# A change to a kernel

A Trainium2 kernel in raw Bass. Each change is traced through the code before it is run; then its result is given, and at the end why.

## The inputs

From the reference program:

~~~python
kernel_name = 'mk_decoder_preln_d2_seqx_r8_1dfb91'
~~~

The reference program's inputs, by name, type and shape:

~~~text
x: float32 [8, 128, 128]
ctx_1024: float32 [8, 128, 128]
mask_Bx1xSxS2_ik1: int32 [8, 1, 128, 128]
L0_attn_W_in: float32 [128, 128]
L0_attn_W_val: float32 [128, 128]
L0_attn_W_q: float32 [128, 128]
L0_attn_W_mix: float32 [4, 128]
L0_attn_W_rout: float32 [128, 128]
L0_attn_W_up: float32 [128, 128]
L0_attn_W_gate: float32 [128, 128]
L0_attn_W_down: float32 [128, 128]
L0_attn_logit_decay: float32 [4, 32]
L0_attn_initial_state: float32 [4, 32]
L0_xattn_Wq: float32 [128, 128]
L0_xattn_bq: float32 [128]
L0_xattn_Wk: float32 [128, 128]
L0_xattn_bk: float32 [128]
L0_xattn_Wv: float32 [128, 128]
L0_xattn_bv: float32 [128]
L0_xattn_Wo: float32 [128, 128]
L0_xattn_bo: float32 [128]
L0_ffn_router_w: float32 [16, 128]
L0_ffn_bias: float32 [16]
L0_ffn_gate_w: float32 [16, 128, 128]
L0_ffn_up_w: float32 [16, 128, 128]
L0_ffn_down_w: float32 [16, 128, 128]
L0_ffn_sh_gate_w: float32 [128, 256]
L0_ffn_sh_up_w: float32 [128, 256]
L0_ffn_sh_down_w: float32 [256, 128]
L1_attn_lt_w_in: float32 [384, 128]
L1_attn_lt_b_in: float32 [384]
L1_attn_lt_w_out: float32 [128, 128]
L1_attn_lt_b_out: float32 [128]
L1_attn_st_w_in: float32 [384, 128]
L1_attn_st_b_in: float32 [384]
L1_attn_st_w_out: float32 [128, 128]
L1_attn_st_b_out: float32 [128]
L1_attn_protos: float32 [8, 128]
L1_attn_fus_w: float32 [128, 256]
L1_attn_fus_b: float32 [128]
L1_ffn_centroids: float32 [8, 128]
L1_ffn_W1: float32 [8, 128, 512]
L1_ffn_b1: float32 [8, 512]
L1_ffn_W2: float32 [8, 512, 128]
L1_ffn_b2: float32 [8, 128]
~~~

## The kernel

This version passes the check below. Parts that the changes do not touch are left out, as marked.

~~~python
from contextlib import ExitStack
import concourse.bass as bass
from concourse import mybir
F32 = mybir.dt.float32
F16 = mybir.dt.float16
BF16 = mybir.dt.bfloat16
I32 = mybir.dt.int32
ALU = mybir.AluOpType
ACT = mybir.ActivationFunctionType
X = mybir.AxisListType.X
B, S, D = 8, 128, 128
H, HD = 16, 8
G, J = 4, 4
SLOT = 32
SPLIT_ROWS = 24
BITS = 6
MAX_SCALE = 256.0
BIG = float(2 ** 100)
EPS = 1e-5
LN_STEPS = 2
NS = 4
E0, E0ALL = 16, 18
E1, FC1 = 8, 4
HALF = 4
DEPTH = 3
SEGS = 8
PAD = 8
SENTINEL, TAKEN = -3e38, 3e38
class Pair:
    def __init__(self, kind, i, n, norm):
        self.kind, self.i, self.n, self.norm = kind, i, n, norm
def one(ap):
    return ap.rearrange("p a n -> p (a n)")
def program(nc, A, out):
    ctx = ExitStack()
    with ctx:
        def sb(name, shape, dt=F32):
            return ctx.enter_context(nc.sbuf_tensor(name, shape, dt))
        def pb(name, cols):
            return ctx.enter_context(nc.psum_tensor(name, [128, cols], F32))
        def sem(name):
            return ctx.enter_context(nc.semaphore(name))
# ... lines 43 to 52 left out
        ident_h = sb("ident_h", [128, 128], F16)
# ... lines 54 to 71 left out
        local_gate = sb("local_gate", [128, B * S])
        states = sb("states", [128, B * S])
# ... lines 74 to 145 left out
        sc = [pb("sc0", 1024), pb("sc1", 1024)]
        bk4, bk5, bk6, bk7 = (pb(f"bk{n}", 512) for n in (4, 5, 6, 7))
        bk7h = bk7[:, :].bitcast(F16)
        bank_a, bank_b = sc[0][:, 0:512], sc[0][:, 512:1024]
        bank_c, bank_d = sc[1][:, 0:512], sc[1][:, 512:1024]
        GATE = (bank_a, bank_b, bk6[:, :])
        UP = (bank_c, bank_d, bk7[:, :])
        AV, SUMS = bk6[:, 0:128], bk6[:, 128:256]
# ... lines 154 to 161 left out
        ln_stats, ln_step, xn_done, xnT_ps, xnT_sb, x_done, x_end = (
            sem(n) for n in ("ln_stats", "ln_step", "xn_done", "xnT_ps", "xnT_sb", "x_done", "x_end"))
# ... lines 164 to 169 left out
        u_hi, u_lo, u_stack_ps, u_qkT, u_s, u_max, u_mhi, u_m, u_qm_ps, u_qmT = (
            sem("u_" + n) for n in ("hi", "lo", "stack_ps", "qkT", "s", "max", "mhi", "m", "qm_ps", "qmT"))
# ... lines 172 to 185 left out
        XN_B, XN_C, XN_D, XN_F = 8, 16, 24, 40
        XT_B, XT_C, XT_D, XT_F = 2, 6, 8, 12
        LN_B, LN_C, LN_D, LN_F = 2, 6, 8, 16
        X_HI = {LN_C: 0, LN_F: 2}
        XN_OF = {LN_C: XN_C, LN_F: XN_F}
        XT_OF = {LN_C: XT_C, LN_F: XT_F}
        UNITS_D = 8
        KIND = {"cross": 0, "long": 0, "segment": 1, "given": 2}
        OUT_B = 4
        OUT_D = 6
        def cross(i):
            return Pair("cross", i, 2 * i, i)
        def long(j):
            return Pair("long", j, UNITS_D + 4 * j, j)
        def segment(j):
            return Pair("segment", j, UNITS_D + 2 + 4 * j, None)
        def given(j):
            return Pair("given", j, UNITS_D + 2 * B + 2 * j, B // 2 + j)
        def slot_of(p):
            return 2 if p.kind == "given" and p.i % 2 == 0 else 0
        def place(n):
            return (n % 2, n // 2) if n < 4 else (n // 2, n % 2)
        def last_of_half(n):
            return max((m for m in range(n) if place(m)[1] == place(n)[1]), default=None)
        def stacks_of(p):
            return (q_seg, k_seg, SPLIT_ROWS + BITS) if p.kind == "segment" else (q_stack, k_stack, SPLIT_ROWS)
        def parts(p, s):
            if p.kind == "given":
                return xn[:, slot_of(p) + s, :], ctx_tok[:, p.i % 2, s, :], ctx_tok[:, p.i % 2, s, :]
            return qkv[:, s, 0:D], qkv[:, s, D:2 * D], qkv[:, s, 2 * D:]
        def attention_b(stage):
            n = B // 2
            for t in range(n + 2):
                stage(cross(t) if t < n else None, cross(t - 1) if 0 <= t - 1 < n else None,
                      cross(t - 2) if t >= 2 else None, nxt=cross(t + 1) if t + 1 < n else None,
                      ahead=LN_C if t == n else None, last=LN_C if t == n + 1 else None)
# ... lines 222 to 232 left out
        B_QK, B_V, B_O = 0, 512, 640
        B_LT, B_ST, B_STO, B_FUS = 768, 1152, 1536, 1664
        def seq(b):
            return one(x_all[:, bass.ds(b, 1), :]) if not isinstance(b, int) else x_all[:, b, :]
# ... lines 237 to 264 left out
            def load_pair(i):
                sp.dma_start(ctx_tok[:, i % 2, :, :], A["ctx"][i]).then_inc(ld_ctx[i % 2], 16)
                sp.dma_start(mask_in[:, i % 2, :, :], A["mask"][i]).then_inc(ld_mask[i % 2], 16)
# ... lines 268 to 285 left out
        def _(pool):
            def rsqrt(group, count, at=0):
                var = ln_var[:, 0:count]
                pool.wait_ge(ln_stats, 2 * group + 2)
                pool.sem_inc(wait_held_p, 1)
                pool.tensor_scalar(var, mv[:, at:at + count, 1], EPS, None, ALU.add).then_inc(ln_step, 1)
                pool.wait_ge(ln_step, LN_STEPS * group + 1)
                pool.tensor_tensor(rstd[:, at:at + count], var, minus_half[:, 0:count], ALU.pow).then_inc(ln_step, 1)
                pool.wait_ge(ln_step, LN_STEPS * group + 2)
            pool.memset(minus_half[:, :], -0.5)
# ... lines 296 to 315 left out
            def weights_low(e, slot):
                pool.wait_ge(c_whi, e + 1)
                pool.tensor_tensor(w0_lo[:, slot, :], w0[:, slot, :], w0_hi[:, slot, :], ALU.subtract)\
                    .then_inc(c_wlo, 1)
            def weights1_low(e, slot):
                pool.wait_ge(f_whi, e + 1)
                pool.tensor_tensor(w1_lo[:, slot, :], w1[:, slot, 0:1024], w1_hi[:, slot, :], ALU.subtract)\
                    .then_inc(f_wlo, 1)
# ... lines 324 to 357 left out
            def segment_rows(p):
                pool.wait_ge(d_bits_m, p.i + 1)
                for k, stack in enumerate((q_seg, k_seg)):
                    for s in range(2):
                        row = stack[:, s, :].rearrange("p (h c) -> p h c", c=SLOT)[:, :, SPLIT_ROWS:SPLIT_ROWS + BITS]
                        op = pool.tensor_copy(row, seg_bits[:, s:s + 1, k * BITS:(k + 1) * BITS]
                                             .to_broadcast([128, H, BITS]))
                op.then_inc(d_bits, 1)
            def split_low(r, s):
                q_all, k_all, _ = stacks_of(r)
                qq, kk, _ = parts(r, s)
                qs = q_all[:, s, :].rearrange("p (h c) -> p h c", c=SLOT)
                ks = k_all[:, s, :].rearrange("p (h c) -> p h c", c=SLOT)
                pool.wait_ge(u_hi, r.n + s + 1)
                pool.tensor_tensor(qs[:, :, 16:24], heads(qq), qs[:, :, 0:8], ALU.subtract)
                pool.tensor_tensor(ks[:, :, 8:16], heads(kk), ks[:, :, 0:8], ALU.subtract).then_inc(u_lo, 1)
# ... lines 374 to 402 left out
            def gated_low(n, k):
                pool.wait_ge(c_ghi, n + 1)
                pool.tensor_tensor(gated_lo[:, k % DEPTH, :], gated[:, k % DEPTH, :], gated_hi[:, k % DEPTH, :],
                                   ALU.subtract).then_inc(c_glo, 1)
# ... lines 407 to 429 left out
        def _(act):
            def evac_xT(dst, src, count):
                act.wait_ge(xnT_ps, count)
                act.activation(dst, src, ACT.Copy).then_inc(xnT_sb, 1)
            def evac_parts(ffn, h):
                t, bank = slice(h * 512, (h + 1) * 512), (bk5, bk4)[h][:, :]
                evac_xT(xnT_all[:, t], bank, XT_OF[ffn] + h + 1)
                act.activation(xT_hi[:, t], bank, ACT.Copy).then_inc(x_hi, 1)
            evac_xT(xnT_all[:, 0:512], bk4[:, :], 1)
            evac_xT(xnT_all[:, 512:1024], bk5[:, :], 2)
# ... lines 440 to 446 left out
            for k, (dst, banks) in enumerate(((cand, (bank_c, bank_d)), (local_gate, (bk4[:, :], bk5[:, :])))):
                for h in range(2):
                    act.wait_ge(a_proj, 3 + 2 * k + h)
                    act.activation(dst[:, h * 512:(h + 1) * 512], banks[h], ACT.Silu).then_inc(a_silu, 1)
            for h in range(2):
                act.wait_ge(a_qs, h + 1)
                act.activation(wg[:, h * 512:(h + 1) * 512], wg[:, h * 512:(h + 1) * 512], ACT.Silu)\
                   .then_inc(a_rs, 1)
            def weights_high(e, count, slot):
                act.wait_ge(ld_w0[slot], 16 * count)
                if not (isinstance(e, int) and e < DEPTH):
                    act.wait_ge(c_y, 2 * e - 4 if not isinstance(e, int) else
                                1 + max(n for n in range(2 * E0ALL) if place(n)[0] == e - DEPTH))
                act.activation(w0_hi[:, slot, :], w0[:, slot, :], ACT.Copy).then_inc(c_whi, 1)
            def weights1_high(e, count, slot):
                act.wait_ge(ld_w1[slot], 16 * count)
                if not (isinstance(e, int) and e < 2):
                    act.wait_ge(f_y, 2 * e - 2)
                act.activation(w1_hi[:, slot, :], w1[:, slot, 0:1024], ACT.Copy).then_inc(f_whi, 1)
            def exp(n, half):
                act.wait_ge(u_st, 2 * n + 2 - half)
                act.activation(probs[:, n % 2, half, :], sc[half][:, :], ACT.Exp, scale=HD ** -0.5).then_inc(u_exp, 1)
            def values_in(r, s):
                if r.n >= 2:
                    act.wait_ge(u_vpad, r.n - 1 + s)
                act.wait_ge(v_ps, r.n + s + 1)
                act.activation(qkv[:, s, 2 * D:], bk6[:, 384:512], ACT.Copy).then_inc(v_sb, 1)
            def inputs(r, s):
                act.wait_ge(u_vpad, r.n - 1 + s)
                act.wait_ge(qk_ps, r.n + s + 1)
                act.activation(qkv[:, s, :], bk5[:, 0:384], ACT.Copy).then_inc(qkv_sb, 1)
            def stacks(n, s):
                act.wait_ge(u_stack_ps, n + 1)
                act.activation(qkT[:, s, :, :].rearrange("p a b -> p (a b)"), bk7h, ACT.Copy).then_inc(u_qkT, 1)
            def stacks_m(n, s):
                act.wait_ge(u_qm_ps, n + 1)
                act.activation(qmT[:, s, :, :].rearrange("p a b -> p (a b)"), bk7h[:, 0:512], ACT.Copy)\
                   .then_inc(u_qmT, 1)
            def stage(r, p, q, nxt=None, late=None, ahead=None, last=None):
                if q:
                    exp(q.n + 1, 1)
                if r and r.kind in ("cross", "long"):
                    evac_xT(xnT[:, :], bk5[:, 0:256], (XT_B if r.kind == "cross" else XT_D) + r.i + 1)
                if q:
                    exp(q.n + 1, 0)
                if r and r.kind == "cross":
                    values_in(r, 0)
                if late:
                    act.wait_ge(d_shT_ps, late.i + 1)
                    act.activation(shortT[:, :, :].rearrange("p s t -> p (s t)"), bk4[:, 0:256], ACT.Copy)\
                       .then_inc(d_shT, 1)
                if p:
                    stacks(p.n + 1, 1)
                if r and r.kind in ("long", "segment"):
                    inputs(r, 0)
                if p:
                    stacks_m(p.n, 0)
                    exp(p.n, 1)
                    exp(p.n, 0)
                if r:
                    if r.kind == "cross":
                        values_in(r, 1)
                    stacks(r.n, 0)
                    if r.kind in ("long", "segment"):
                        inputs(r, 1)
                if q and q.kind == "segment":
                    act.wait_ge(d_short_ps, q.i + 1)
                    act.activation(longT[:, :, :].rearrange("p s t -> p (s t)"), bk4[:, 0:256], ACT.Identity,
                                   bias=lt_bo[:, 0:1]).then_inc(d_long, 1)
                if p:
                    stacks_m(p.n + 1, 1)
                if r and r.kind == "cross" and r.i:
                    weights_high(r.i - 1, 1, r.i - 1)
                if ahead:
                    evac_parts(ahead, 0)
                if ahead == LN_F:
                    weights1_high(0, 1, 0)
                    weights1_high(1, 1, 1)
            attention_b(stage)
            evac_parts(LN_C, 1)
            act.wait_ge(r_low, 1)
            act.activation(sg[:, :, :], sg[:, :, :], ACT.Exp, scale=-1.0).then_inc(r_exp, 1)
            def silu(n, k):
                act.wait_ge(c_gu, n + 1)
                act.activation(silu_h[:, k % DEPTH, :], GATE[k % DEPTH], ACT.Silu).then_inc(c_silu, 1)
            def gated_high(n, k):
                act.wait_ge(c_act, n + 1)
                act.activation(gated_hi[:, k % DEPTH, :], gated[:, k % DEPTH, :], ACT.Copy).then_inc(c_ghi, 1)
# ... lines 535 to 555 left out
            def gelu(n, k):
                for fc in range(FC1):
                    act.wait_ge(f_h, 4 * n + fc + 1)
                    act.activation(hid[:, k % 2, fc, :], (bank_a, bank_b, bank_c, bank_d)[fc], ACT.Gelu,
                                   bias=w1[:, k // 2, 1024 + fc:1025 + fc]).then_inc(f_gelu, 1)
            def hidden_high(n, k):
                for fc in range(2, FC1):
                    act.wait_ge(f_gelu, 4 * n + fc + 1)
                    act.activation(hid_hi[:, k % 2, fc, :], hid[:, k % 2, fc, :], ACT.Copy).then_inc(f_hi_a, 1)
# ... lines 565 to 586 left out
        def _(pe):
            def transposes(dst, first, count, at=0):
                for k in range(count):
                    pe.wait_ge(xn_done, first + k + 1)
                    mm = pe.transpose(dst[:, k * 128:(k + 1) * 128], xn[:, at + k, :], ident[:, :])
                mm.then_inc(xnT_ps, 1)
            def add_bias(dst, at, width):
                pe.matmul(dst, ones_h[:, :], bias[:, at:at + width], start=True, stop=True)
            pe.wait_ge(ld_const, 48)
            transposes(bk4[:, :], 0, 4)
            transposes(bk5[:, :], 4, 4, at=4)
            pe.wait_ge(ld_wa, 32)
            W = {name: wa[:, k * D:(k + 1) * D] for k, name in
                 enumerate(("in", "val", "gate", "q", "up", "rout", "down"))}
            pe.wait_ge(xnT_sb, 2)
            for b in range(B):
                mm = pe.matmul(bk6[:, NS * b:NS * b + NS], xnT_all[:, b * S:(b + 1) * S], wa[:, 7 * D:],
                               start=True, stop=True)
            mm.then_inc(a_mix_ps, 1)
            def project(bank, name, h):
                pe.matmul(bank, W[name], xnT_all[:, h * 512:(h + 1) * 512], start=True, stop=True)\
                  .then_inc(a_proj, 1)
            for k, (bank, name) in enumerate(((bank_a, "in"), (bank_b, "in"), (bank_c, "val"), (bank_d, "val"),
                                              (bk4[:, :], "gate"), (bk5[:, :], "gate"))):
                project(bank, name, k % 2)
            pe.wait_ge(a_mix, 1)
            for b in range(B):
                mm = pe.transpose((bk6, bk7)[b // HALF][:, b % HALF * 128:b % HALF * 128 + 128],
                                  mix_rep[:, b, :], ident[:, :])
            mm.then_inc(a_mixT, 1)
            for h in range(2):
                pe.wait_ge(a_sig, h + 1)
                project((bank_a, bank_b)[h], "q", h)
                pe.wait_ge(a_silu, h + 1)
                project((bank_c, bank_d)[h], "up", h)
            for h in range(2):
                pe.wait_ge(a_silu, 3 + h)
                pe.wait_ge(a_upg, h + 1)
                pe.wait_ge(a_read, h + 1)
                for b in range(HALF):
                    t = slice(h * 512 + b * 128, h * 512 + b * 128 + 128)
                    dst = (bk4, sc[0])[h][:, b * 128:(b + 1) * 128]
                    pe.matmul(dst, states[:, t], W["rout"], start=True, stop=False)
                    mm = pe.matmul(dst, local_gate[:, t], W["down"], start=False, stop=True)
                mm.then_inc(a_out, 1)
            def stack_T(p, s):
                n = p.n + s
                pe.wait_ge(u_lo, n + 1)
                if n >= 2:
                    pe.wait_ge(u_qmT, n - 1)
                if s == 0 and p.kind == "segment":
                    pe.wait_ge(d_bits, p.i + 1)
                q_all, k_all, _ = stacks_of(p)
                for g in range(G):
                    pe.transpose(bk7h[:, g * 128:(g + 1) * 128], q_all[:, s, g * 128:(g + 1) * 128], ident_h[:, :])
                for g in range(G):
                    mm = pe.transpose(bk7h[:, 512 + g * 128:640 + g * 128], k_all[:, s, g * 128:(g + 1) * 128],
                                      ident_h[:, :])
                mm.then_inc(u_stack_ps, 1)
            def mask_pass(dst, mask, swap):
                wide = dst.rearrange("p (g q) -> p g q", g=G)
                if swap:
                    pe.matmul(wide, mask, ident_b[:, :].unsqueeze(1).to_broadcast([128, G, S]), start=True, stop=True)
                else:
                    pe.matmul(wide, ident_b[:, :], mask.unsqueeze(1).to_broadcast([128, G, S]), start=True, stop=True)
            def heads(p, s, half, rows, stationary, moving, swap):
                mask = p.kind == "given"
                if mask:
                    for jj in range(2):
                        mask_pass(sc[half][:, jj * 512:(jj + 1) * 512], mask_b[:, p.i % 2, s, :], swap)
                for g in range(G):
                    for jj in range(2):
                        r = slice(32 * (2 * half + jj), 32 * (2 * half + jj) + rows)
                        mm = pe.matmul(sc[half][:, jj * 512 + g * 128:jj * 512 + (g + 1) * 128],
                                       stationary(r, g), moving(r, g), start=not mask, stop=True,
                                       skip_group_check=mask)
                return mm
            def scores(p, s, half):
                n = p.n + s
                rows = SPLIT_ROWS + BITS if p.kind == "segment" else SPLIT_ROWS
                pe.wait_ge(u_qkT, n + 1)
                if p.kind == "given":
                    pe.wait_ge(e_mask, p.i + 1)
                if half == 0 and n >= 2:
                    pe.wait_ge(u_exp, 2 * n - 2)
                if half == 1 and n >= 1:
                    pe.wait_ge(u_exp, 2 * n - 1)
                heads(p, s, half, rows, lambda r, g: qkT[r, s, g, :], lambda r, g: qkT[r, s, 4 + g, :],
                      False).then_inc(u_s, 1)
            def scores_T(q, s, half, more):
                n = q.n + s
                pe.wait_ge(u_qmT, n + 1)
                if half == 0 and more:
                    pe.wait_ge(u_max, 2 * n + 3)
                heads(q, s, half, SLOT, lambda r, g: qkT[r, s, 4 + g, :], lambda r, g: qmT[r, s, g, :],
                      True).then_inc(u_st, 1)
            def stack_maxima(p, s, following):
                n, q_all = p.n + s, stacks_of(p)[0]
                pe.wait_ge(u_m, n + 1)
                if following:
                    pe.wait_ge(u_qkT, n + 2)
                for g in range(G):
                    mm = pe.transpose(bk7h[:, g * 128:(g + 1) * 128], q_all[:, s, g * 128:(g + 1) * 128],
                                      ident_h[:, :])
                mm.then_inc(u_qm_ps, 1)
            FROM_LAST = tuple(reversed(range(J)))
            def numerators(n, s, r):
                pe.wait_ge(u_vpad, n + 1)
                if n >= 1:
                    pe.wait_ge(u_norm, n)
                if r and r.kind == "cross":
                    pe.wait_ge(v_sb, r.n + 2 - s)
                for i in FROM_LAST:
                    if i % 2 == 1:
                        pe.wait_ge(u_exp, 2 * n + 2 - i // 2)
                    for g in range(G):
                        c = slice((i % 2 * G + g) * 128, (i % 2 * G + g + 1) * 128)
                        pe.matmul(AV[32 * g:32 * g + 32, :], v_pad[:, s, g, 32 * i:32 * i + 32],
                                  probs[:, s, i // 2, c], start=i == J - 1, stop=i == 0)
            def sums(n, s):
                for i in FROM_LAST:
                    for g in range(G):
                        c = slice((i % 2 * G + g) * 128, (i % 2 * G + g + 1) * 128)
                        mm = pe.matmul(SUMS[32 * g:32 * g + 32, :], ones_pad[:, 32 * i:32 * i + 32],
                                       probs[:, s, i // 2, c], start=i == J - 1, stop=i == 0)
                mm.then_inc(u_av, 1)
            def normed(r):
                if r.kind == "cross":
                    if r.i:
                        pe.wait_ge(rope_rd, r.n)
                    transposes(bk5[:, 0:256], XN_B + r.n, 2)
                else:
                    if r.i:
                        pe.wait_ge(qkv_sb, 4 * r.i)
                    transposes(bk5[:, 0:256], XN_D + 2 * r.norm, 2)
            def inputs(r, s, q):
                if r.kind == "cross":
                    pe.wait_ge(ld_ctx_t[r.i % 2], 16 * (r.i // 2) + 16)
                    pe.wait_ge(xnT_sb, XT_B + r.i + 1)
                    if s == 1:
                        pe.wait_ge(rope_rd, r.n + 1)
                    context = ctxT[:, r.i % 2, s, :]
                    add_bias(bk5[:, :], B_QK, 512)
                    out_q = bk5[:, :].rearrange("p (a b c) -> p a b c", a=2, b=2)
                    for k, lhs in enumerate((xnT[:, s * S:(s + 1) * S], context)):
                        mm = pe.matmul(out_q[:, :, k, :], lhs,
                                       wb[:, 2 * k * D:2 * (k + 1) * D].rearrange("p (a c) -> p a c", a=2),
                                       start=False, stop=True, skip_group_check=True)
                    mm.then_inc(qk_ps, 1)
                    if s == 1:
                        pe.wait_ge(v_sb, r.n + 1)
                    if q:
                        pe.wait_ge(u_norm, q.n + 1 + s)
                    add_bias(bk6[:, 384:512], B_V, 128)
                    pe.matmul(bk6[:, 384:512], context, wb[:, 4 * D:5 * D], start=False, stop=True,
                              skip_group_check=True).then_inc(v_ps, 1)
                elif r.kind in ("long", "segment"):
                    at, bias = (0, B_LT) if r.kind == "long" else (3, B_ST)
                    pe.wait_ge(xnT_sb, XT_D + r.i + 1)
                    if s == 1 or r.kind == "segment":
                        pe.wait_ge(qkv_sb, r.n + s - UNITS_D)
                    add_bias(bk5[:, 0:384], bias, 384)
                    pe.matmul(bk5[:, 0:384], xnT[:, s * S:(s + 1) * S], wd[:, at * D:(at + 3) * D],
                              start=False, stop=True, skip_group_check=True).then_inc(qk_ps, 1)
                    if s == 1 and r.kind == "long":
                        if r.i >= 1:
                            pe.wait_ge(d_lx, 9 * r.i - 3)
                        if r.i >= 2:
                            pe.wait_ge(x_done, OUT_D + r.i - 1)
                        for k in range(2):
                            mm = pe.matmul(bk4[:, 384 + 8 * k:392 + 8 * k], xnT[:, k * S:(k + 1) * S], wd[:, 10 * D:],
                                           start=True, stop=True)
                        mm.then_inc(d_seg_ps, 1)
            def segments(r):
                pe.wait_ge(d_onehot, r.i + 1)
                for s in range(2):
                    mm = pe.matmul(bk4[:, 400 + 8 * s:408 + 8 * s], ones_f[:, :], onehot[:, s, :],
                                   start=True, stop=True)
                mm.then_inc(d_cnt_ps, 1)
            def outputs(q):
                pe.wait_ge(u_norm, q.n + 2)
                if q.kind == "given":
                    pe.wait_ge(x_done, OUT_D + B // 2)
                    if q.i:
                        pe.wait_ge(x_end, q.i)
                    for s in range(2):
                        mm = pe.transpose(bk4[:, 256 + 128 * s:384 + 128 * s], aoT[:, 2, s, :], ident[:, :])
                    mm.then_inc(given_ps, 1)
                if q.kind == "cross":
                    pe.wait_ge(x_done, 2 + q.i)
                    for s in range(2):
                        dst = bk4[:, 256 + 128 * s:384 + 128 * s]
                        add_bias(dst, B_O, 128)
                        mm = pe.matmul(dst, aoT[:, 0, s, :], wb[:, 5 * D:], start=False, stop=True,
                                       skip_group_check=True)
                    mm.then_inc(o_ps, 1)
            def late_projections(late, r):
                pe.wait_ge(u_norm, late.n + 2)
                pe.wait_ge(x_done, OUT_D + late.i)
                if r.kind == "segment":
                    pe.wait_ge(d_lx, 9 * r.i + 6)
                pe.matmul(bk4[:, 0:256], wd[:, 6 * D:7 * D], aoT[:, 0, :, :].rearrange("p s t -> p (s t)"),
                          start=True, stop=True)
                for s in range(2):
                    dst = bk4[:, 256 + 128 * s:384 + 128 * s]
                    add_bias(dst, B_STO, 128)
                    mm = pe.matmul(dst, aoT[:, 1, s, :], wd[:, 7 * D:8 * D], start=False, stop=True,
                                   skip_group_check=True)
                mm.then_inc(d_short_ps, 1)
            def late_transposes(late):
                pe.wait_ge(d_short, late.i + 1)
                pe.wait_ge(d_long, late.i + 1)
                for s in range(2):
                    mm = pe.transpose(bk4[:, 128 * s:128 * s + 128], short[:, s, :], ident[:, :])
                mm.then_inc(d_shT_ps, 1)
            def late_fusion(late):
                pe.wait_ge(d_shT, late.i + 1)
                for s in range(2):
                    dst = bk4[:, 256 + 128 * s:384 + 128 * s]
                    add_bias(dst, B_FUS, 128)
                    pe.matmul(dst, longT[:, s, :], wd[:, 8 * D:9 * D], start=False, stop=False,
                              skip_group_check=True)
                    mm = pe.matmul(dst, shortT[:, s, :], wd[:, 9 * D:10 * D], start=False, stop=True,
                                   skip_group_check=True)
                mm.then_inc(o_ps, 1)
            def stage(r, p, q, nxt=None, late=None, ahead=None, last=None):
                if p:
                    scores(p, 0, 0)
                if q:
                    scores_T(q, 1, 1, p)
                if p:
                    stack_T(p, 1)
                if r and r.kind in ("cross", "long"):
                    normed(r)
                if late:
                    late_transposes(late)
                if q:
                    scores_T(q, 1, 0, p)
                if p:
                    scores(p, 0, 1)
                if r:
                    inputs(r, 0, q)
                    if r.kind == "segment":
                        segments(r)
                if q:
                    numerators(q.n + 1, 1, r)
                if p:
                    stack_maxima(p, 0, True)
                if q:
                    sums(q.n + 1, 1)
                if late:
                    late_fusion(late)
                if p:
                    scores(p, 1, 0)
                    scores_T(p, 0, 1, True)
                if r:
                    stack_T(r, 0)
                if p:
                    scores_T(p, 0, 0, True)
                    scores(p, 1, 1)
                if r:
                    inputs(r, 1, q)
                if q and q.kind == "segment":
                    late_projections(q, r)
                elif q and q.kind != "long":
                    outputs(q)
                if p:
                    numerators(p.n, 0, r)
                    stack_maxima(p, 1, r)
                    sums(p.n, 0)
                if ahead:
                    transposes(bk5[:, :], XN_OF[ahead], 4, at=4)
            pe.wait_ge(ready, 4)
            pe.wait_ge(made, 2)
            pe.wait_ge(ld_wb, 7 * 16)
            attention_b(stage)
            def logits(ffn, h, weights, width):
                pe.wait_ge(xnT_sb, XT_OF[ffn] + h + 1)
                for b in range(HALF * h, HALF * (h + 1)):
                    mm = pe.matmul(bk6[:, width * b:width * (b + 1)], xnT_all[:, b * S:(b + 1) * S], weights,
                                   start=True, stop=True)
                if h == 1:
                    mm.then_inc(r_ps, 1)
            def gate_up(e, n, k):
                slot, h = k // 2 % DEPTH, k % 2
                if isinstance(n, int):
                    e, h = place(n)
                    slot = e % DEPTH
                if h == 0:
                    pe.wait_ge(c_wlo, e + 1)
                t = slice(h * 512, (h + 1) * 512)
                for bank, c in ((GATE[k % DEPTH], slice(0, 128)), (UP[k % DEPTH], slice(128, 256))):
                    pe.matmul(bank, w0_hi[:, slot, c], xT_hi[:, t], start=True, stop=False)
                    pe.matmul(bank, w0_lo[:, slot, c], xT_hi[:, t], start=False, stop=False)
                    mm = pe.matmul(bank, w0_hi[:, slot, c], xT_lo[:, t], start=False, stop=True)
                mm.then_inc(c_gu, 1)
            def down(n, k):
                slot = place(n)[0] % DEPTH if isinstance(n, int) else k // 2 % DEPTH
                pe.wait_ge(c_ghi, n + 1)
                pe.wait_ge(c_glo, n + 1)
                if not (isinstance(n, int) and n < 2):
                    pe.wait_ge(c_acc, n - 1)
                for b in range(HALF):
                    t = slice(b * 128, (b + 1) * 128)
                    dst, g_hi, g_lo = (bk4, bk5)[k % 2][:, t], gated_hi[:, k % DEPTH, t], gated_lo[:, k % DEPTH, t]
                    pe.matmul(dst, g_hi, w0_hi[:, slot, 256:384], start=True, stop=False)
                    pe.matmul(dst, g_hi, w0_lo[:, slot, 256:384], start=False, stop=False)
                    mm = pe.matmul(dst, g_lo, w0_hi[:, slot, 256:384], start=False, stop=True)
                mm.then_inc(c_y, 1)
            pe.wait_ge(u_norm, UNITS_D)
# ... lines 897 to 899 left out
            gate_up(1, 1, 1)
            transposes(bk4[:, :], XN_C + 4, 4)
            logits(LN_C, 1, r_w[:, 0:E0], E0)
            pe.wait_ge(x_lo, 2)
            pe.wait_ge(r_low, 1)
            gate_up(0, 2, 2)
            for k in range(2 * DEPTH):
                down(k, k)
                gate_up((k + 3) // 2, k + 3, (k + 3) % (2 * DEPTH))
            with pe.Fori(1, E0ALL // DEPTH - 1) as p:
                for k in range(2 * DEPTH):
                    down(2 * DEPTH * p + k, k)
                    gate_up(DEPTH * p + (k + 3) // 2, 2 * DEPTH * p + k + 3, (k + 3) % (2 * DEPTH))
            last = 2 * E0ALL - 2 * DEPTH
            for k in range(2 * DEPTH):
                down(last + k, k)
                if k < DEPTH:
                    gate_up((last + k + 3) // 2, last + k + 3, k + 3)
            attention_de(stage)
            def hidden(e, n, k):
# ... lines 920 to 923 left out
                for fc in range(FC1):
# ... lines 925 to 928 left out
                    pe.matmul(bank, w1_lo[:, slot, c], xT_hi[:, t], start=False, stop=False)
                    pe.matmul(bank, w1_hi[:, slot, c], xT_lo[:, t], start=False, stop=True).then_inc(f_h, 1)
            def mixed(n, k, first):
                slot, h = k // 2, k % 2
# ... lines 933 to 988 left out
        def _(dve):
            def norm_stats(first, count, group, at=0, early=0):
                dve.sem_inc(wait_held, 1)
                for k in range(early, count):
                    op = dve.bn_stats(stats[:, at + k, :], seq(first + k))
                op.then_inc(ln_stats, 1)
                dve.wait_ge(ln_stats, 2 * group + 1)
                dve.sem_inc(wait_held, 1)
                for k in range(count):
                    op = dve.bn_aggr(mv[:, at + k, :], stats[:, at + k, :])
                op.then_inc(ln_stats, 1)
            def early_stats(first, count):
                dve.sem_inc(wait_held, 1)
                for k in range(count):
                    dve.bn_stats(stats[:, k, :], seq(first + k))
            def norm_apply(first, count, group, at=0, scale=rstd):
                dve.wait_ge(ln_step, LN_STEPS * group + LN_STEPS)
                for k in range(count):
                    dve.tensor_scalar(xn[:, at + k, :], seq(first + k), mv[:, at + k, 0:1],
                                      scale[:, at + k:at + k + 1], ALU.subtract, ALU.mult).then_inc(xn_done, 1)
# ... lines 1009 to 1016 left out
            def step(op):
                steps[0] += 1
                op.then_inc(a_scan, 1)
                dve.wait_ge(a_scan, steps[0])
            step(dve.tensor_reduce(mix_m[:, :], mix, X, ALU.max))
            dve.tensor_tensor(mix_e[:, :, :], mix, mix_m[:, :].unsqueeze(2).to_broadcast([128, B, NS]), ALU.subtract)\
               .then_inc(a_sub, 1)
            dve.wait_ge(a_exp, 1)
            step(dve.tensor_reduce(mix_m[:, :], mix_e[:, :, :], X, ALU.add))
            step(dve.reciprocal(mix_m[:, :], mix_m[:, :]))
            step(dve.tensor_tensor(mix_e[:, :, :], mix_e[:, :, :], mix_m[:, :].unsqueeze(2).to_broadcast([128, B, NS]),
                                   ALU.mult))
            for b in range(B):
                op = dve.tensor_copy(mix_rep[:, b, :].rearrange("p (n c) -> p n c", n=NS),
                                     mix_e[:, b, :].unsqueeze(2).to_broadcast([128, NS, D // NS]))
            op.then_inc(a_mix, 1)
            dve.wait_ge(ld_const, 48)
            dve.tensor_copy(ident_h[:, :], ident[:, :])
            dve.tensor_copy(ident_b[:, :], ident[:, :])
            dve.wait_ge(made, 1)
            dve.scalar_tensor_tensor(bias[:, :], bias_hi[:, :], ident[0:2, 1:2], bias_in[:, :], ALU.mult, ALU.subtract)\
               .then_inc(made, 1)
            def update(h):
                t = slice(h * 512, (h + 1) * 512)
                dve.wait_ge(a_silu, h + 1)
                dve.tensor_tensor(cand[:, t], cand[:, t], wg[:, t], ALU.mult).then_inc(a_upd, 1)
            def scan(h):
                dve.wait_ge(a_upd, h + 1)
                for b in range(HALF * h, HALF * (h + 1)):
                    tb = slice(b * S, (b + 1) * S)
                    op = dve.tensor_tensor_scan(states[:, tb], decay[:, 0:1].to_broadcast([128, S]), cand[:, tb],
                                                decay_in[:, 1:2], ALU.mult, ALU.add)
                step(op)
            def read(h):
                t = slice(h * 512, (h + 1) * 512)
                dve.wait_ge(a_proj, 7 + 2 * h)
                dve.tensor_tensor(wg[:, t], (bank_a, bank_b)[h], states[:, t], ALU.mult).then_inc(a_qs, 1)
                dve.wait_ge(a_proj, 8 + 2 * h)
                dve.wait_ge(a_silu, 3 + h)
                dve.tensor_tensor(local_gate[:, t], (bank_c, bank_d)[h], local_gate[:, t], ALU.mult).then_inc(a_upg, 1)
                if h == 0:
                    update(1)
                dve.wait_ge(a_mixT, 1)
                dve.wait_ge(a_rs, h + 1)
                dve.tensor_tensor(states[:, t], (bk6, bk7)[h][:, :], wg[:, t], ALU.mult).then_inc(a_read, 1)
            def add_read(h):
                xs = x_all[:, HALF * h:HALF * (h + 1), :].rearrange("p b d -> p (b d)")
                dve.wait_ge(a_out, h + 1)
                dve.tensor_tensor(xs, (bk4, sc[0])[h][:, 0:512], xs, ALU.add).then_inc(x_done, 1)
            update(0)
            scan(0)
            read(0)
            scan(1)
            add_read(0)
            dve.wait_ge(x_done, 1)
            norm_stats(0, 2, LN_B)
            read(1)
            norm_apply(0, 2, LN_B)
            add_read(1)
            dve.wait_ge(x_done, 2)
            def maxima(p, s, half):
                n, (q_all, _, top) = p.n + s, stacks_of(p)
                dve.wait_ge(u_s, 2 * n + half + 1)
                dve.tensor_reduce(smax[:, s, 8 * half:8 * half + 8],
                                  sc[half][:, :].rearrange("p (h k) -> p h k", k=S), X, ALU.max).then_inc(u_max, 1)
                if half == 0:
                    return
                slots = q_all[:, s, :].rearrange("p (g j c) -> p g j c", g=G, c=SLOT)
                m = smax[:, s, :].rearrange("p (j g) -> p g j", j=J)
                dve.wait_ge(u_max, 2 * n + 2)
                dve.tensor_scalar(slots[:, :, :, top], m, -1.0 / MAX_SCALE, None, ALU.mult).then_inc(u_mhi, 1)
                dve.wait_ge(u_mhi, n + 1)
                dve.scalar_tensor_tensor(slots[:, :, :, top + 1], m, -1.0 / MAX_SCALE, slots[:, :, :, top],
                                         ALU.mult, ALU.subtract).then_inc(u_m, 1)
            def normalise(q, s):
                n = q.n + s
                dve.wait_ge(u_av, n + 1)
                dve.reciprocal(inv_sum[:, s, :], SUMS).then_inc(u_rsum, 1)
                if s == 0 and q.i:
                    free = {"cross": (o_ps, q.i), "long": (d_short_ps, q.i), "segment": (d_short_ps, q.i),
                            "given": (given_ps, q.i)}[q.kind]
                    dve.wait_ge(*free)
                dve.wait_ge(u_rsum, n + 1)
                dve.tensor_tensor(aoT[:, KIND[q.kind], s, :], AV, inv_sum[:, s, :], ALU.mult).then_inc(u_norm, 1)
            def rotate(p, s):
                n = p.n + s
                dve.wait_ge(qk_ps, n + 1)
                if n >= 2:
                    dve.wait_ge(u_lo, n - 1)
                dve.tensor_tensor(rope_c[:, s, :], bk5[:, 0:256], rope[:, 0:256], ALU.mult)
                dve.tensor_tensor(rope_s[:, s, :], bk5[:, 256:512], rope[:, 256:512], ALU.mult).then_inc(rope_rd, 1)
                dve.wait_ge(rope_rd, n + 1)
                dve.tensor_tensor(qkv[:, s, 0:2 * D], rope_c[:, s, :], rope_s[:, s, :], ALU.add).then_inc(rope_m, 1)
            def inputs_segment(p):
                i = p.i
                logits = bk4[:, 384:400].rearrange("p (s e) -> p s e", s=2)
                each = lambda a: a.unsqueeze(2).to_broadcast([128, 2, SEGS])
                falling = small[:, 0:SEGS].unsqueeze(1).to_broadcast([128, 2, SEGS])
                dve.wait_ge(d_seg_ps, i + 1)
                dve.tensor_reduce(seg_m[:, :, 0], logits, X, ALU.max).then_inc(d_lx, 1)
# ... lines 1117 to 1134 left out
            def counts(p):
                i = p.i
                in_each = bk4[:, 400:416].rearrange("p (s e) -> p s e", s=2)
                dve.wait_ge(d_cnt_ps, i + 1)
                dve.tensor_tensor(seg_cnt[:, :, :], in_each, onehot[:, :, :], ALU.mult).then_inc(d_lx, 1)
                dve.wait_ge(d_lx, 9 * i + 6)
                dve.tensor_reduce(seg_m[:, :, 2], seg_cnt[:, :, :], X, ALU.add).then_inc(d_lx, 1)
            def alone(p):
                i = p.i
                dve.wait_ge(d_lx, 9 * i + 7)
                dve.tensor_scalar(lone[:, :, 0], seg_m[:, :, 2], 1.0, None, ALU.is_equal)
                dve.tensor_scalar(lone[:, :, 1], seg_m[:, :, 2], 1.0, None, ALU.not_equal).then_inc(d_lx, 1)
                dve.wait_ge(d_lx, 9 * i + 8)
                for s in range(2):
                    op = dve.tensor_scalar(lone_x[:, s, :], xn[:, s, :], lone[:, s, 0:1], None, ALU.mult)
                op.then_inc(d_lx, 1)
            def masks_given(p):
                i = p.i
                dve.wait_ge(ld_mask[i % 2], 16 * (i // 2) + 16)
                if i:
                    dve.wait_ge(e_mask, i)
                dve.tensor_scalar(masked[:, :, :], mask_in[:, i % 2, :, :], 0, None, ALU.is_equal).then_inc(e_any, 1)
                dve.wait_ge(e_any, 3 * i + 1)
                dve.tensor_reduce(mask_any[:, :, 0], masked[:, :, :], X, ALU.min).then_inc(e_any, 1)
                dve.wait_ge(e_any, 3 * i + 2)
                dve.tensor_scalar(mask_any[:, :, 1], mask_any[:, :, 0], 0.0, None, ALU.is_equal).then_inc(e_any, 1)
            def inputs_given(p):
                i = p.i
                dve.wait_ge(e_any, 3 * i + 3)
                for s in range(2):
                    op = dve.tensor_scalar(mask_b[:, i % 2, s, :], masked[:, s, :], mask_any[:, s, 1:2], -BIG, ALU.mult,
                                           ALU.mult)
                op.then_inc(e_mask, 1)
            def outputs(q):
                at = bk4[:, 256:512].rearrange("p (s d) -> p s d", s=2)
                if q.kind == "cross":
                    dve.wait_ge(o_ps, q.i + 1)
                    dve.tensor_tensor(both(q.i), at, both(q.i), ALU.add).then_inc(x_done, 1)
                elif q.kind == "given":
                    dve.wait_ge(given_ps, q.i + 1)
                    dve.tensor_tensor(both(q.i), at, both(q.i), ALU.add).then_inc(x_end, 1)
                elif q.kind == "segment":
                    dve.wait_ge(o_ps, OUT_B + q.i + 1)
                    dve.tensor_tensor(both(q.i), at, both(q.i), ALU.add).then_inc(x_done, 1)
            def short_rows(q):
                dve.wait_ge(d_long, q.i + 1)
                for s in range(2):
                    op = dve.scalar_tensor_tensor(short[:, s, :], bk4[:, 256 + 128 * s:384 + 128 * s],
                                                  lone[:, s, 1:2], lone_x[:, s, :], ALU.mult, ALU.add)
                op.then_inc(d_short, 1)
            def low_part(ffn, h):
                t = slice(h * 512, (h + 1) * 512)
                dve.wait_ge(x_hi, X_HI[ffn] + h + 1)
                dve.tensor_tensor(xT_lo[:, t], xnT_all[:, t], xT_hi[:, t], ALU.subtract).then_inc(x_lo, 1)
            def both(i):
                return x_all[:, 2 * i:2 * i + 2, :]
            def stage(r, p, q, nxt=None, late=None, ahead=None, last=None):
                if p:
                    maxima(p, 0, 0)
                if q:
                    normalise(q, 0)
                if p:
                    maxima(p, 0, 1)
                if r and r.kind == "cross":
                    rotate(r, 0)
                if r and r.kind == "segment":
                    counts(r)
                if ahead:
                    if ahead == LN_C:
                        dve.wait_ge(x_done, 4)
                    else:
                        dve.wait_ge(x_end, 2)
                    norm_stats(0, 4, ahead, at=4)
                if last:
                    low_part(last, 0)
                if p:
                    maxima(p, 1, 0)
                if late:
                    outputs(late)
                if q:
                    normalise(q, 1)
                if p:
                    maxima(p, 1, 1)
                if ahead:
                    norm_apply(0, 4, ahead, at=4)
                if nxt:
                    if nxt.kind == "given":
# ... lines 1222 to 1224 left out
                        masks_given(nxt)
                        dve.wait_ge(x_done, OUT_D + nxt.i + 1)
                    norm_stats(2 * nxt.i, 2, (LN_B if nxt.kind == "cross" else LN_D) + nxt.norm, at=slot_of(nxt))
                elif r and r.kind == "given":
                    inputs_given(r)
                if r and r.kind == "cross":
                    rotate(r, 1)
                if r and r.kind == "long":
                    inputs_segment(segment(r.i))
                if q and q.kind == "segment":
# ... lines 1235 to 1239 left out
                if nxt:
# ... lines 1241 to 1244 left out
                    if r and r.kind == "segment":
                        dve.wait_ge(d_lx, 9 * r.i + 9)
                    norm_apply(2 * nxt.i, 2, (LN_B if nxt.kind == "cross" else LN_D) + nxt.norm, at=at, scale=scale)
                if q and q.kind in ("cross", "given"):
                    outputs(q)
                if last:
                    if last == LN_C:
                        dve.wait_ge(x_done, 5)
                    else:
                        dve.wait_ge(x_end, 3)
# ... lines 1255 to 1258 left out
            attention_b(stage)
            dve.wait_ge(x_done, 2 + B // 2)
            norm_stats(4, 4, LN_C + 1, early=2)
            norm_apply(4, 4, LN_C + 1)
            low_part(LN_C, 1)
            chain = [0]
            def link(op):
                chain[0] += 1
                op.then_inc(chained, 1)
                dve.wait_ge(chained, chain[0])
            def top(k, values, rest, width):
                for b in range(B):
                    op = dve.max(top8[:, b, :], values[:, b, :])
                link(op)
                link(dve.memset(top8[:, :, k:], SENTINEL))
                for b in range(B):
                    op = dve.match_replace(rest[:, b, :], top8[:, b, :], values[:, b, :], TAKEN)
                link(op)
                link(dve.tensor_scalar(picked[:, :, 0:width], rest[:, :, 0:width], TAKEN, None, ALU.is_equal))
            def gate(n, k):
                dve.wait_ge(c_silu, n + 1)
                dve.tensor_tensor(gated[:, k % DEPTH, :], UP[k % DEPTH], silu_h[:, k % DEPTH, :], ALU.mult)\
                   .then_inc(c_act, 1)
# ... lines 1282 to 1314 left out
            def route_ranked():
                wide = lambda a: a[:, :, :].unsqueeze(3).to_broadcast([128, B, 4, 4])
                scores = sg_b[:, :, :].rearrange("p b (g c) -> p b g c", c=4)
                r4 = ranked[:, :, 0:E0].rearrange("p b (g c) -> p b g c", c=4)
                link(dve.tensor_tensor(r4, scores, wide(g_sel), ALU.mult))
                link(dve.tensor_tensor(r4, r4, wide(g_out), ALU.add))
            def route_weights():
                top(4, ranked, left, E0)
                link(dve.tensor_tensor(sg[:, :, :], sg[:, :, :], picked[:, :, :], ALU.mult))
                link(dve.tensor_reduce(wsum[:, :], sg[:, :, :], X, ALU.add))
                link(dve.tensor_scalar(wsum[:, :], wsum[:, :], 1e-20, None, ALU.add))
                link(dve.reciprocal(wsum[:, :], wsum[:, :]))
                link(dve.scalar_tensor_tensor(comb[:, E0ALL - E0:, :].rearrange("p e b -> p b e"), sg[:, :, :], 2.5,
                                              wsum[:, :].unsqueeze(2).to_broadcast([128, B, E0]), ALU.mult, ALU.mult))
# ... lines 1329 to 1331 left out
            def of_step(n):
                return place(n)[0], n, n, place(n)[1], last_of_half(n)
# ... lines 1334 to 1365 left out
            def split_hidden(n, k):
                for fc in range(2):
                    dve.wait_ge(f_gelu, 4 * n + fc + 1)
                    dve.tensor_copy(hid_hi[:, k % 2, fc, :], hid[:, k % 2, fc, :]).then_inc(f_hi_d, 1)
                for fp, high in enumerate((f_hi_d, f_hi_a)):
                    fc = slice(2 * fp, 2 * fp + 2)
                    dve.wait_ge(high, 2 * n + 2)
                    dve.tensor_tensor(hid_lo[:, k % 2, fc, :], hid[:, k % 2, fc, :], hid_hi[:, k % 2, fc, :],
                                      ALU.subtract).then_inc(f_lo, 1)
# ... lines 1375 to 1402 left out
def kernel(**inputs):
# ... lines 1404 to 1407 left out
    T = lambda name: a[name].T
# ... lines 1409 to 1413 left out
    angle = np.arange(S, dtype=np.float32)[:, None] * np.tile(inv.astype(np.float32), 2 * H)[None, :]
# ... lines 1415 to 1421 left out
    down = np.concatenate([a[R0 + "sh_down_w"].reshape(2, 128, D), a[R0 + "down_w"]])
    fus = T(L1 + "fus_w")
    arrays = {
# ... lines 1425 to 1429 left out
        "small": np.tile(np.concatenate([np.arange(8, 0, -1), np.tril(np.ones((4, 4)), -1).ravel(), code.ravel()])
# ... lines 1431 to 1452 left out
    for name, value in arrays.items():
        value = np.ascontiguousarray(value)
        feed["in_" + name] = value
        args[name] = nc.dram_tensor("in_" + name, value.shape, mybir.dt.from_np(value.dtype), kind="ExternalInput").ap()
    out = nc.dram_tensor("out", (B, S, D), F32, kind="ExternalOutput").ap()
# ... lines 1458 to 1460 left out
~~~

## The check

Each version is built for the chip and then run in the instruction-level simulator with its race detector on. The run must end, and the outputs must be finite and agree with the reference within bounds. A version can fail by a data race, a semaphore race, a deadlock, NaN or inf, wrong values, a read of memory that it has not written, or a refusal by the build. The simulator fills memory that was never written with NaN and refuses most reads of bytes that still belong to an earlier tile.

## Change 1, to the kernel above

~~~diff
--- before.py
+++ after.py
@@ -504,9 +504,11 @@
                     exp(p.n, 1)
                     exp(p.n, 0)
                 if r:
-                    if r.kind == "cross":
+                    if r.kind == "cross" and p:
                         values_in(r, 1)
                     stacks(r.n, 0)
+                    if r.kind == "cross" and not p:
+                        values_in(r, 1)
                     if r.kind in ("long", "segment"):
                         inputs(r, 1)
                 if q and q.kind == "segment":
@@ -619,16 +621,6 @@
                 project((bank_a, bank_b)[h], "q", h)
                 pe.wait_ge(a_silu, h + 1)
                 project((bank_c, bank_d)[h], "up", h)
-            for h in range(2):
-                pe.wait_ge(a_silu, 3 + h)
-                pe.wait_ge(a_upg, h + 1)
-                pe.wait_ge(a_read, h + 1)
-                for b in range(HALF):
-                    t = slice(h * 512 + b * 128, h * 512 + b * 128 + 128)
-                    dst = (bk4, sc[0])[h][:, b * 128:(b + 1) * 128]
-                    pe.matmul(dst, states[:, t], W["rout"], start=True, stop=False)
-                    mm = pe.matmul(dst, local_gate[:, t], W["down"], start=False, stop=True)
-                mm.then_inc(a_out, 1)
             def stack_T(p, s):
                 n = p.n + s
                 pe.wait_ge(u_lo, n + 1)
@@ -665,6 +657,8 @@
                 n = p.n + s
                 rows = SPLIT_ROWS + BITS if p.kind == "segment" else SPLIT_ROWS
                 pe.wait_ge(u_qkT, n + 1)
+                if n == 0 and half == 0:
+                    pe.wait_ge(x_done, 2)
                 if p.kind == "given":
                     pe.wait_ge(e_mask, p.i + 1)
                 if half == 0 and n >= 2:
@@ -710,6 +704,20 @@
                         mm = pe.matmul(SUMS[32 * g:32 * g + 32, :], ones_pad[:, 32 * i:32 * i + 32],
                                        probs[:, s, i // 2, c], start=i == J - 1, stop=i == 0)
                 mm.then_inc(u_av, 1)
+            def read_out(h):
+                pe.wait_ge(a_silu, 3 + h)
+                pe.wait_ge(a_upg, h + 1)
+                pe.wait_ge(a_read, h + 1)
+                for b in range(HALF):
+                    t = slice(h * 512 + b * 128, h * 512 + b * 128 + 128)
+                    dst = (bk4, sc[0])[h][:, b * 128:(b + 1) * 128]
+                    pe.matmul(dst, states[:, t], W["rout"], start=True, stop=False)
+                    mm = pe.matmul(dst, local_gate[:, t], W["down"], start=False, stop=True)
+                mm.then_inc(a_out, 1)
+            def keep_busy(bank, count):
+                for _ in range(count):
+                    pe.matmul(bank.rearrange("p (g q) -> p g q", g=G), ident_h[:, :],
+                              ident_h[:, :].unsqueeze(1).to_broadcast([128, G, S]), start=True, stop=True)
             def normed(r):
                 if r.kind == "cross":
                     if r.i:
@@ -816,8 +824,12 @@
                     scores_T(q, 1, 1, p)
                 if p:
                     stack_T(p, 1)
+                if r and r.kind == "long" and not p:
+                    keep_busy(bank_d, 7)
                 if r and r.kind in ("cross", "long"):
                     normed(r)
+                if r and not p:
+                    keep_busy(bank_d, 2)
                 if late:
                     late_transposes(late)
                 if q:
@@ -839,6 +851,11 @@
                 if p:
                     scores(p, 1, 0)
                     scores_T(p, 0, 1, True)
+                if r and r.kind == "cross" and not p:
+                    read_out(1)
+                    keep_busy(bank_d, 2)
+                if r and r.kind == "long" and not p:
+                    keep_busy(bank_d, 10)
                 if r:
                     stack_T(r, 0)
                 if p:
@@ -856,9 +873,12 @@
                     sums(p.n, 0)
                 if ahead:
                     transposes(bk5[:, :], XN_OF[ahead], 4, at=4)
+            read_out(0)
             pe.wait_ge(ready, 4)
             pe.wait_ge(made, 2)
             pe.wait_ge(ld_wb, 7 * 16)
+            pe.wait_ge(a_silu, 4)
+            keep_busy(bk5[:, :], 18)
             attention_b(stage)
             def logits(ffn, h, weights, width):
                 pe.wait_ge(xnT_sb, XT_OF[ffn] + h + 1)
@@ -1072,8 +1092,6 @@
             norm_stats(0, 2, LN_B)
             read(1)
             norm_apply(0, 2, LN_B)
-            add_read(1)
-            dve.wait_ge(x_done, 2)
             def maxima(p, s, half):
                 n, (q_all, _, top) = p.n + s, stacks_of(p)
                 dve.wait_ge(u_s, 2 * n + half + 1)
@@ -1197,6 +1215,9 @@
                     maxima(p, 0, 1)
                 if r and r.kind == "cross":
                     rotate(r, 0)
+                if r and r.kind == "cross" and not p:
+                    add_read(1)
+                    dve.wait_ge(x_done, 2)
                 if r and r.kind == "segment":
                     counts(r)
                 if ahead:
~~~

### Trace

1. The diff, in order.
   - ACT `stage`: for a cross `r` with no `p`, `values_in(r, 1)` moves behind `stacks(r.n, 0)` (bk6[384:512], bk7h, qkv, `v_sb`, `u_qkT`).
   - PE: the read-out loop over h is removed (bk4, sc[0][0:512], `a_out`, waits on `a_silu`, `a_upg`, `a_read`).
   - PE `scores`: for n == 0, half 0, `x_done` >= 2 is added.
   - PE: `read_out(h)` and `keep_busy(bank, count)` are defined.
   - PE `stage`: `keep_busy(bank_d, ...)` appears before and after `normed`. `read_out(1)` plus busy matmuls come before `stack_T(r, 0)`.
   - PE before `attention_b`: `read_out(0)`, a wait `a_silu` >= 4, and 18 matmuls into bk5.
   - DVE: `add_read(1)` and its `x_done` >= 2 wait move from before the stages to behind `rotate(r, 0)`.

2. ACT order at t=0 (r=cross(0), n=0). It was evac_xT, values_in(0), values_in(1), stacks(0). It is now evac_xT, values_in(0), stacks(0), values_in(1).
   - PE issues `inputs(r,0)`, `read_out(1)`, `stack_T(r,0)`, `inputs(r,1)`.
   - `stack_T` needs `u_lo` >= 1. `inputs(r,1)` needs `rope_rd` >= 1 and `v_sb` >= 1. Neither needs ACT's later item.
   - `stacks` waits for `u_stack_ps` >= 1, which is issued before `v_ps` reaches 2, so the new order matches PE's order. No cycle.

3. Does the swap lose an ordering for bk6[384:512]? Formerly `u_qkT` >= 1 implied `v_sb` = 2; now it does not.
   - The next writer is `inputs(cross(1), 0)` at t=1. Its `if s == 1: pe.wait_ge(v_sb, r.n + 1)` does not apply.
   - Before that write it runs `pe.wait_ge(xnT_sb, XT_B + r.i + 1)` = 4. The fourth increment is `evac_xT` of ACT's t=1 stage, issued after `values_in(cross(0),1)`.
   - The PSUM page of the Trainium skill states ScalarE queues are strict FIFO, and the kernel's one-increment-for-several-operations style rests on that too. `xnT_sb` = 4 therefore covers the read of bk6.
   - `copy_values` is partly left out; its wait cannot be checked.

4. `read_out(0)`: its waits are `a_silu` 3, `a_upg` 1, `a_read` 1, the same as before. It writes bk4, whose last reader is the Silu counted by `a_silu` 3, and gives `a_out` = 1. DVE's `add_read(0)` takes it before `norm_stats(0, 2, LN_B)`. No wait of this call depends on later PE work.

5. `keep_busy(bk5[:, :], 18)`: the last reader of bk5 is the Silu of "gate" h=1.
   - The `a_silu` increments are cand h0, h1 = 1, 2 and local_gate h0, h1 = 3, 4. The added wait for 4 covers that read.
   - `ident_h` is written by DVE ahead of the operation that brings `made` to 2, and `made` >= 2 is waited.
   - Operands: fp16 stationary [128,128] and fp16 moving broadcast [128,4,128]; output 512 fp32, exactly one bank, start and stop both true. The view matches `mask_pass`. Legal.

6. `keep_busy(bank_d, 2)` at t=0 comes before `read_out(1)`, so before the `a_upg` >= 2 wait. Can it overwrite the "up" h=1 product that DVE's `read(1)` still reads?
   - `normed(cross(0))` precedes it, and its transposes wait `xn_done` >= XN_B + 1 = 9 and then 10.
   - DVE issues `norm_stats(0,2)`, `read(1)`, `norm_apply(0,2)`. Increments 9 and 10 come from `norm_apply`, behind all of `read(1)`.
   - VectorE is also strict FIFO, so `xn_done` = 10 implies the bank_d read has ended. ACT's read of bank_d ended at `a_silu` 2. This access is ordered.

7. The other removed h=1 waits. `inputs(r,0)` writes bk6[384:512], which was read by `read(0)`; `a_read` >= 1 in `read_out(0)` closes it. bk7 was read by `read(1)`, and `stack_T` writes bk7h only after `read_out(1)` waits `a_read` >= 2. bk5 is closed by step 5.

8. Cycle around `read_out(1)` and `add_read(1)`.
   - PE needs `a_silu` 4, `a_upg` 2, `a_read` 2, all produced before DVE enters the stages.
   - DVE's `rotate(r,0)` needs `qk_ps` 1, issued in `inputs(r,0)` before `read_out(1)`. That needs `xnT_sb` 3, ACT's first stage item.
   - `add_read(1)` then needs `a_out` 2, and PE reaches it without anything DVE issues after `rotate(r,0)`.
   - `stack_T(r,0)` waits `u_lo` 1, from Pool after `u_hi`. The `split_high` lines are left out, but a DVE placement would also be released, because `a_out` 2 comes before `stack_T`.
   - The left-out producers of `ready` and `ld_wb` are not visible; no printed line ties them to `a_out` or `x_done`.

9. sc[0][0:512] holds the h=1 read-out until `add_read(1)` reads it.
   - The t=0 busy work goes to bank_d, a different bank, and t=0 has no `scores`.
   - At t=1 the first `scores(p,0,0)` has n=0, half=0 and waits `x_done` >= 2. `add_read(0)` gives 1 and `add_read(1)` gives 2.
   - The count 3 comes from `outputs(cross(0))` at t=2. All increments are DVE's, in order, so no other one can stand in.
   - `scores(p,0,1)` writes sc[1]; the busy matmuls there precede it on PE.

10. Are x rows 4..7 read before `add_read(1)`? At t=0 the next `norm_stats` is `2*nxt.i` = 2, rows 2 and 3. It stands behind the moved add and its wait in any case. Rows 4 and 5 are read at t=1. `outputs` for cross(0) still moves `x_done` to 3, matching `2 + q.i` thresholds. `ahead` waits 4 and `last` waits 5 as before. The count sequence is unchanged.

11. `read_out(1)` operands: `states` and `local_gate` h=1 stay live longer. No printed line overwrites them before `a_out` 2. Allocation lines 74 to 145 are left out, so an alias cannot be judged.

12. Busy matmuls for `long` with no `p`.
   - At the start of the second attention the last `down` has n = 35 and waits `c_ghi` >= 36.
   - `gated_high` waits `c_act` n+1, which `gate` raises after reading `UP[k % DEPTH]`, bank_d among them. All bank_d reads are finished.
   - Seven, two and ten matmuls then write it. The following `scores` for n=8 are later on PE. `attention_de` is partly left out; for a `long` `r`, with `p` empty only at its first trip, no score in bank_d is live.

13. Repetition: `if r and r.kind == "cross" and not p` holds only at t=0. At t=1..3 `p` exists; at t=4 and 5 `r` is None. So `read_out(1)` and `add_read(1)` each run once, on matching trips.

14. Weighing. No fault follows from the printed lines. The riskiest new access is the busy write to bank_d before the `a_upg` wait; `xn_done` >= 10, raised behind `read(1)` on DVE, closes it. Next is sc[0], closed by the new `x_done` >= 2 wait, and then bk6, closed by `xnT_sb` >= 4. What remains is unseen aliasing or unseen waits. The forecast is a pass.

Verdict before the run: it passes the check (chance of passing: 85 in 100).

### Result

The version passed the check. It also gave the right result on a Trainium2 chip.

## Why change 1 passed

A near version failed with a data race:

~~~text
PsumBankConflict: PSUM bank conflict (core 0): PE WRITE(sc0) and the earlier DVE READ(sc0) both use PSUM bank 0, partitions 0-31, and nothing orders them: the earlier instruction is DVE instruction #67 and engine PE is only synchronized with DVE instructions through #66.
Prior Instruction I-6507 : DVE TensorTensor wait:S[a_out]>=2 out=[dt.float32@x_all_set+512:[[1024, 128], [1, 512]]] in=[dt.float32@sc0_set:[[1024, 128], [1, 512]], dt.float32@x_all_set+512:[[1024, 128], [1, 512]]] op=AluOpType.add  update:S[x_done]++1
[cut]
~~~

From that version to this one:

~~~diff
--- before.py
+++ after.py
@@ -658,4 +658,6 @@
                 rows = SPLIT_ROWS + BITS if p.kind == "segment" else SPLIT_ROWS
                 pe.wait_ge(u_qkT, n + 1)
+                if n == 0 and half == 0:
+                    pe.wait_ge(x_done, 2)
                 if p.kind == "given":
                     pe.wait_ge(e_mask, p.i + 1)
~~~

The riskiest place is PSUM bank 0. `read_out(1)` writes its product into `sc[0]`, and `add_read(1)` reads it into `x_all`. Before the change `add_read(1)` stood ahead of the stages on DVE, so ahead of `rotate(r, 0)`. The first score needs `u_qkT`, which leads back through `u_stack_ps` and `u_lo` to the rotated data (part of that chain, `split_high`, is left out). Waiting on the rotation therefore likely covered the read too.

The change puts `add_read(1)` behind `rotate(r, 0)`, so that chain no longer reaches it. `scores(p, 0, 0)` at t=1 writes `sc[0]`, and only `if n == 0 and half == 0: pe.wait_ge(x_done, 2)` orders it. `add_read(0)` brings `x_done` to 1 and `add_read(1)` to 2; the next increment is `outputs(cross(0))` at t=2.

The near version lacks exactly this wait. Its message names the DVE read I-6507, with `wait:S[a_out]>=2` and `x_done` as its update, which is `add_read(1)`. PE is synchronized through DVE #66 only, while the read is #67; #66 is likely the last operation of `rotate(r, 0)`. The deciding rule, from the message and the PSUM page of the Trainium skill, is that two engines on one bank and quadrant must be ordered. The near version on a chip: not run.

The trace in hindsight. The forecast was right. Step 9 decided it: it names `sc[0]`, the first score at t=1 and the `x_done` count of 2, and shows that count 3 comes only at t=2. Step 14 ranks another bank first and this one second, though the near version's run shows that this wait is the one needed. Steps 3, 8, 11 and 12 touch left-out lines: `copy_values`, `split_high`, the producers of `ready` and `ld_wb`, the allocations and `attention_de`. Step 12's "with `p` empty only at its first trip" is a guess there. The pass settles these doubts for the simulator, and the chip run gave the right result.

To carry over. When a read of a PSUM bank moves behind the operation whose semaphore chain used to release that bank's next writer, check that the writer is still ordered behind the moved read, for example by a wait on a count which the moved read itself, or a later compute operation of its engine, raises.
